# A change to a kernel

A Trainium2 kernel in Tile for eight cores. Each change is traced through the code before it is run; then its result is given, and at the end why.

## The inputs

From the reference program:

~~~python
kernel_name = 'mk_xattn_ffn_d1_seqx_r4_b990bf'
~~~

The reference program's inputs, by name, type and shape, before any split over the cores:

~~~text
x: bfloat16 [4, 512, 512]
ctx_2048: bfloat16 [4, 1024, 512]
L0_xattn_Wq: bfloat16 [512, 512]
L0_xattn_Wg: bfloat16 [512, 512]
L0_xattn_bg: bfloat16 [512]
L0_xattn_Wkv: bfloat16 [1024, 512]
L0_xattn_Wo: bfloat16 [512, 512]
L0_ffn_Wr: bfloat16 [512, 8]
L0_ffn_We: bfloat16 [8, 512, 512]
L0_ffn_be: bfloat16 [8, 512]
~~~

## The kernel

This version passes the check below.

~~~python
import contextlib
from concourse import bass, mybir
from concourse.libnrt import (
    PhysicalAddress,
    get_dma_mask_from_physical,
    logical_to_physical_core_id,
)
BF = mybir.dt.bfloat16
F32 = mybir.dt.float32
AF = mybir.ActivationFunctionType
ALU = mybir.AluOpType
WARM = 16
EPS2_HI = 134.0 * 2.0**-26
def input_shard_spec():
    return {
        "x": (("core_a", "core_b"), "hbm", None),
        "ctx_2048": (("core_a", "core_b"), "hbm", None),
    }
def kernel(tc, ins, outs):
    ET = mybir.EngineType
    with tc.manual_schedule(engines={ET.PE, ET.Activation, ET.DVE, ET.SP, ET.Pool}):
        _body(tc, ins, outs)
def _body(tc, ins, outs):
    nc = tc.nc
    out = outs[0]
    x, ctx = ins["x"], ins["ctx_2048"]
    Wq, Wg, bg = ins["L0_xattn_Wq"], ins["L0_xattn_Wg"], ins["L0_xattn_bg"]
    Wkv, Wo = ins["L0_xattn_Wkv"], ins["L0_xattn_Wo"]
    Wr, We, be = ins["L0_ffn_Wr"], ins["L0_ffn_We"], ins["L0_ffn_be"]
    groups = [list(range(8))]
    with (
        tc.sbuf_pool(name="const", bufs=1) as cp,
        tc.sbuf_pool(name="work", bufs=2) as wp,
        tc.psum_pool(name="ps", bufs=4) as pp,
        contextlib.ExitStack() as es,
    ):
        def mm_tile(shape, name):
            return pp.tile(shape, F32, tag="mm", bufs=4, name=name)
        def tp_tile(shape, name, dt=BF):
            return pp.tile(shape, dt, tag="tp", bufs=2, name=name)
        wkT = cp.tile([128, 4, 512], BF, name="wkT")
        wvT = cp.tile([128, 4, 512], BF, name="wvT")
        wqT = cp.tile([128, 4, 512], BF, name="wqT")
        wgT = cp.tile([128, 4, 512], BF, name="wgT")
        xT = cp.tile([128, 4, 256], BF, name="xT")
        woT = cp.tile([128, 4, 512], BF, name="woT")
        ctxT = cp.tile([128, 4, 512], BF, name="ctxT")
        ctx_sb = cp.tile([128, 4, 512], BF, name="ctx_sb")
        x_sb = cp.tile([128, 2, 512], BF, name="x_sb")
        wo_sb = cp.tile([128, 4, 512], BF, name="wo_sb")
        we_sb = [cp.tile([128, 4, 512], BF, name=f"we_sb{e}") for e in range(8)]
        wr_sb = cp.tile([128, 4, 8], BF, name="wr_sb")
        be_sb = cp.tile([64, 512], BF, name="be_sb")
        bg4 = cp.tile([128, 128], BF, name="bg4")
        gT = cp.tile([64, 128], BF, name="gT")
        def rows(ap):
            return ap.rearrange("(j p) d -> p j d", p=128)
        def load_T(dst, src, r0, r1, d0=0):
            nc.sync.dma_start(out=dst[:, :, d0 : d0 + r1 - r0], in_=src[r0:r1, :], transpose=True)
        ctx_r = rows(ctx[0])
        nc.sync.dma_start(out=ctx_sb[:, 0, :], in_=ctx_r[:, 0, :])
        nc.scalar.dma_start(out=ctx_sb[:, 1, :], in_=ctx_r[:, 1, :])
        load_T(wkT, Wkv, 0, 256)
        load_T(wkT, Wkv, 256, 512, 256)
        load_T(wvT, Wkv, 512, 1024)
        load_T(xT, x[0], 0, 256)
        load_T(wqT, Wq, 0, 512)
        load_T(wgT, Wg, 0, 512)
        load_T(woT, Wo, 0, 512)
        nc.sync.dma_start(out=wo_sb[:], in_=rows(Wo))
        def hold(ld, after, reason):
            tc.add_manual_dep(
                ld.ins, after.ins.name,
                mybir.DependencyInfo(mybir.DependencyClass.Sync, mybir.DependencyReason.DATA), reason=reason)
        def load_expert(e, after=None, j0=0, j1=4):
            ld = nc.sync.dma_start(out=we_sb[e][:, j0:j1, :], in_=rows(We[e])[:, j0:j1, :])
            if after is not None:
                hold(ld, after, "the exchange goes first on the DMA engines")
        ident = cp.tile([128, 128], BF, name="ident")
        ones = cp.tile([128, 128], BF, name="ones")
        mhalf = cp.tile([128, 1], F32, name="mhalf")
        nc.vector.memset(ones[:], 1.0)
        nc.vector.memset(mhalf[:], -0.5)
        nc.gpsimd.affine_select(
            out=ident[:], in_=ones[:], compare_op=ALU.is_equal, fill=0.0, base=0,
            pattern=[[-1, 128]], channel_multiplier=1,
        )
        nc.gpsimd.dma_start(out=ctx_sb[:, 2:4, :], in_=ctx_r[:, 2:4, :])
        bd = cp.tile([128, 4, 128], BF, name="bd")
        ksc = cp.tile([128, 64], BF, name="ksc")
        nc.vector.memset(ksc[:], 0.0)
        nc.vector.memset(bd[:], 0.0)
        eps_p = cp.tile([128, 32], BF, name="eps_p")
        nc.vector.memset(eps_p[:], 0.0)
        nc.vector.memset(eps_p[0:2, :], 2e-6 - EPS2_HI)
        nc.vector.memset(eps_p[0:1, :], EPS2_HI)
        va = [cp.tile([128, 16, 33], BF, name=f"va{s}") for s in range(4)]
        for s in range(4):
            nc.gpsimd.memset(va[s][:, :, 32:33], 1.0)
        nmean_w = cp.tile([128, 128], BF, name="nmean_w")
        nc.vector.memset(nmean_w[:], -1.0 / 512.0)
        wrx = cp.tile([128, 4, 18], BF, name="wrx")
        nc.vector.memset(wrx[:, :, 8:9], 1.0 / 512.0)
        nc.vector.memset(wrx[:, :, 17:18], 0.0)
        nc.gpsimd.memset(be_sb[:], 0.0)
        nc.gpsimd.memset(bg4[:], 0.0)
        nc.gpsimd.memset(gT[:], 0.0)
        nc.sync.dma_start(out=be_sb[0:8, :], in_=be[:, :])
        nc.sync.dma_start(out=be_sb[32:40, :], in_=be[:, :])
        nc.gpsimd.dma_start(out=x_sb[:, 0, :], in_=rows(x[0])[:, 0, :])
        warm = mm_tile([128, 128], "warm")
        for _ in range(WARM):
            nc.tensor.matmul(warm[:], lhsT=ones[:], rhs=ones[:], start=True, stop=True)
        dve_pid = nc.vector.partition_id()
        def evac(eng, dst, src):
            if eng == "v":
                return nc.vector.tensor_copy(out=dst, in_=src)
            return nc.scalar.copy(out=dst, in_=src)
        def transpose_rows(src, dst, eng):
            ps = tp_tile([128, 4, 128], "tp_ps")
            for dt in range(4):
                nc.tensor.transpose(ps[:, dt, :], src[:, dt * 128 : dt * 128 + 128], ident[:])
            return evac(eng, dst, ps[:])
        chunks = [(0, 0, 256), (0, 256, 256), (1, 0, 256), (1, 256, 64), (1, 320, 64), (1, 384, 64), (1, 448, 64)]
        sends = [(0, 0, 256), (1, 0, 256), (2, 0, 128), (2, 128, 128)] + [(c, 0, n) for c, (t, f0, n) in enumerate(chunks) if c > 2]
        mark = cp.tile([128, 1], F32, name="mark")
        kva = cp.tile([128, 8, 132], BF, name="kva")
        allr = [cp.tile([128, 8, n], BF, name=f"allr{c}") for c, (t, f0, n) in enumerate(chunks)]
        kvpool = tc.psum_pool(name="kvpool", bufs=1)
        kp_ = kvpool.__enter__()
        kvps = kp_.tile([128, 4, 33], F32, name="kvps")
        def k_mm(s, kp=None, f0=0, n=512):
            kp = kp or mm_tile([128, 512], "kp")
            for dt in range(4):
                nc.tensor.matmul(
                    kp[:, f0 : f0 + n], lhsT=ctxT[:, dt, s * 128 : s * 128 + 128], rhs=wkT[:, dt, f0 : f0 + n],
                    start=dt == 0, stop=dt == 3)
            return kp
        def k_exp(kp):
            ek = wp.tile([128, 512], BF, name="ek")
            nc.scalar.activation(ek[:], kp[:], AF.Exp)
            return ek
        def k_ev(kp):
            return k_phi(kp, k_exp(kp))
        def k_phi(kp, ek):
            return k_max(kp, k_min(ek))
        def k_min(ek):
            rk = wp.tile([128, 512], BF, name="rk")
            nc.vector.tensor_scalar(out=rk[:], in0=ek[:], scalar1=1.0, scalar2=None, op0=ALU.min)
            return rk
        def k_max(kp, rk):
            kf = wp.tile([128, 512], BF, name="kf", bufs=4)
            nc.vector.scalar_tensor_tensor(out=kf[:], in0=kp[:], scalar=0.0, in1=rk[:], op0=ALU.max, op1=ALU.add)
            return kf
        def v_tile(s, between=None):
            vp = tp_tile([128, 16, 32], "vp3", F32) if s == 3 else mm_tile([128, 16, 32], "vp")
            for dt in range(4):
                if dt == 2 and between is not None:
                    between()
                nc.tensor.matmul(vp[:], lhsT=ctxT[:, dt, s * 128 : s * 128 + 128], rhs=wvT[:, dt, :], start=dt == 0, stop=dt == 3)
            nc.scalar.copy(out=va[s][:, :, 0:32], in_=vp[:])
        def kv_acc(s, kf):
            for g in range(4):
                for j in range(4):
                    h = 4 * g + j
                    nc.tensor.matmul(
                        kvps[32 * j : 32 * j + 32, g, :], lhsT=kf[:, h * 32 : h * 32 + 32], rhs=va[s][:, h, :],
                        start=(s == 0 and g == 0), stop=(s == 3), skip_group_check=True,
                    )
        mv = cp.tile([128, 2, 2], F32, name="mv")
        mr3 = cp.tile([128, 2, 3], BF, name="mr3")
        xcT = cp.tile([128, 4, 256], BF, name="xcT")
        xnT = cp.tile([128, 4, 256], BF, name="xnT")
        sums = cp.tile([128, 2], F32, name="sums")
        nmean = cp.tile([128, 1], F32, name="nmean")
        def mean_parts(t):
            nc.gpsimd.tensor_copy(out=mr3[:, t, 0:1], in_=mv[:, t, 0:1])
            nc.gpsimd.tensor_tensor(out=mr3[:, t, 1:2], in0=mv[:, t, 0:1], in1=mr3[:, t, 0:1], op=ALU.subtract)
        def rstd(t):
            with nc.allow_low_precision("rstd is a matmul operand"):
                nc.gpsimd.tensor_tensor(out=mr3[:, t, 2:3], in0=mv[:, t, 1:2], in1=mhalf[:], op=ALU.pow)
        def stats_dve(t):
            st = wp.tile([128, 6], F32, name="bn_st")
            nc.vector.bn_stats(out=st[:], in_=x_sb[:, t, :])
            nc.vector.bn_aggr(out=mv[:, t, :], in_=st[:])
            mean_parts(t)
            nc.gpsimd.tensor_scalar_add(mv[:, t, 1:2], mv[:, t, 1:2], 1e-5)
            rstd(t)
        def sum_act(t):
            junk = wp.tile([128, 512], BF, name="junk")
            nc.scalar.activation(junk[:], x_sb[:, t, :], AF.Identity, accum_out=sums[:, 0:1])
            nc.gpsimd.tensor_scalar(out=nmean[:], in0=sums[:, 0:1], scalar1=-1.0 / 512.0, scalar2=None, op0=ALU.mult)
            nc.gpsimd.tensor_scalar(out=mv[:, t, 0:1], in0=sums[:, 0:1], scalar1=1.0 / 512.0, scalar2=None, op0=ALU.mult)
            mean_parts(t)
        def var_act(t):
            junk = wp.tile([128, 512], BF, name="junk")
            nc.scalar.activation(junk[:], x_sb[:, t, :], AF.Square, bias=nmean[:], scale=1.0, accum_out=sums[:, 1:2])
            nc.gpsimd.tensor_scalar(
                out=mv[:, t, 1:2], in0=sums[:, 1:2], scalar1=1.0 / 512.0, scalar2=1e-5, op0=ALU.mult, op1=ALU.add)
            rstd(t)
        def spread_mean(t):
            sp = tp_tile([128, 128], "spm", F32)
            for i in range(2):
                nc.tensor.matmul(sp[:], lhsT=mr3[:, t, i : i + 1].to_broadcast([128, 128]), rhs=ident[:], start=i == 0, stop=i == 1)
            return sp
        def spread_rstd(t):
            sp = tp_tile([128, 128], "spr", F32)
            nc.tensor.matmul(sp[:], lhsT=mr3[:, t, 2:3].to_broadcast([128, 128]), rhs=ident[:], start=True, stop=True)
            rb = wp.tile([128, 128], BF, name="rb")
            nc.scalar.copy(out=rb[:], in_=sp[:])
            return rb
        def center_x(t, sp):
            ts = slice(t * 128, t * 128 + 128)
            nc.vector.tensor_tensor(
                out=xcT[:, :, ts], in0=xT[:, :, ts], in1=sp[:].unsqueeze(1).to_broadcast([128, 4, 128]), op=ALU.subtract)
        def normalize(t, rb):
            ts = slice(t * 128, t * 128 + 128)
            (nc.vector if t else nc.gpsimd).tensor_tensor(
                out=xnT[:, :, ts], in0=xcT[:, :, ts], in1=rb[:].unsqueeze(1).to_broadcast([128, 4, 128]), op=ALU.mult)
        transpose_rows(ctx_sb[:, 0, :], ctxT[:, :, 0:128], "v")
        early = transpose_rows(ctx_sb[:, 1, :], ctxT[:, :, 128:256], "a")
        hold(nc.gpsimd.dma_start(out=x_sb[:, 1, :], in_=rows(x[0])[:, 1, :]), early, "the value weights go first on the DMA engines")
        kp0 = k_mm(0, None, 0, 256)
        transpose_rows(ctx_sb[:, 2, :], ctxT[:, :, 256:384], "v")
        kp1 = k_mm(1, None, 0, 256)
        transpose_rows(ctx_sb[:, 3, :], ctxT[:, :, 384:512], "a")
        stats_dve(0)
        kp2 = k_mm(2, None, 0, 256)
        k_mm(0, kp0, 256, 256)
        ek0 = k_exp(kp0)
        kf0 = k_phi(kp0, ek0)
        k_mm(1, kp1, 256, 256)
        ek1 = k_exp(kp1)
        kf1 = k_phi(kp1, ek1)
        nc.gpsimd.dma_start(out=wr_sb[:], in_=rows(Wr))
        sum_act(1)
        k_mm(2, kp2, 256, 256)
        ek2 = k_exp(kp2)
        kf2 = k_phi(kp2, ek2)
        var_act(1)
        nc.gpsimd.dma_start(out=bg4[0:4, :], in_=bg.rearrange("(g p) -> g p", p=128))
        nc.gpsimd.remote_dma_hostgen_rebase()
        kp3 = k_mm(3)
        ek3 = k_exp(kp3)
        spm0 = spread_mean(0)
        rb0 = spread_rstd(0)
        center_x(0, spm0)
        normalize(0, rb0)
        v_tile(0)
        v_tile(1)
        spm1 = spread_mean(1)
        center_x(1, spm1)
        n1 = []
        v_tile(2, lambda: n1.append(spread_rstd(1)))
        rk3 = k_min(ek3)
        normalize(1, n1[0])
        kf3 = k_max(kp3, rk3)
        v_tile(3)
        cps = tp_tile([128, 8], "cps", F32)
        for dt in range(4):
            nc.tensor.matmul(cps[:], lhsT=nmean_w[:], rhs=wr_sb[:, dt, :], start=dt == 0, stop=dt == 3)
        wrc = wp.tile([128, 4, 8], F32, name="wrc")
        nc.vector.tensor_tensor(
            out=wrc[:], in0=wr_sb[:], in1=cps[:].unsqueeze(1).to_broadcast([128, 4, 8]), op=ALU.add)
        nc.vector.tensor_copy(out=wrx[:, :, 0:8], in_=wrc[:])
        nc.vector.tensor_tensor(out=wrx[:, :, 9:17], in0=wrc[:], in1=wrx[:, :, 0:8], op=ALU.subtract)
        qf = cp.tile([128, 4, 256], BF, name="qf")
        th = cp.tile([128, 4, 256], BF, name="th")
        def q_mm(g2, ggs, qp=None):
            qp = qp or mm_tile([128, 2, 256], "qp")
            for gg in ggs:
                g = g2 * 2 + gg
                for dt in range(4):
                    nc.tensor.matmul(qp[:, gg, :], lhsT=wqT[:, dt, g * 128 : g * 128 + 128], rhs=xnT[:, dt, :], start=dt == 0, stop=dt == 3)
            return qp
        def q_exp(qp):
            eq = wp.tile([128, 2, 256], BF, name="eq")
            nc.scalar.activation(eq[:], qp[:], AF.Exp)
            return eq
        def q_phi(g2, qp, eq):
            rq = wp.tile([128, 2, 256], BF, name="rq")
            nc.vector.tensor_scalar(out=rq[:], in0=eq[:], scalar1=1.0, scalar2=None, op0=ALU.min)
            nc.vector.scalar_tensor_tensor(out=qf[:, 2 * g2 : 2 * g2 + 2, :], in0=qp[:], scalar=0.0, in1=rq[:], op0=ALU.max, op1=ALU.add)
        def g_mm(g2, ggs, gp=None):
            gp = gp or mm_tile([128, 2, 256], "gp")
            for gg in ggs:
                for dt in range(4):
                    nc.tensor.matmul(
                        gp[:, gg, :], lhsT=wgT[:, dt, (g2 * 2 + gg) * 128 : (g2 * 2 + gg) * 128 + 128], rhs=xnT[:, dt, :],
                        start=dt == 0, stop=dt == 3)
            return gp
        def g_one(g):
            gp = mm_tile([128, 1, 256], "gp1")
            for dt in range(4):
                nc.tensor.matmul(gp[:, 0, :], lhsT=wgT[:, dt, g * 128 : g * 128 + 128], rhs=xnT[:, dt, :], start=dt == 0, stop=dt == 3)
            return gp
        def g_tanh(g, gp):
            nc.scalar.activation(th[:, g, :], gp[:, g % gp.shape[1], :], AF.Tanh, bias=bgT[:, g : g + 1], scale=0.5)
        woc = cp.tile([128, 4, 512], BF, name="woc")
        def center(g, eng):
            if eng == "a":
                nc.scalar.activation(woc[:, g, :], woT[:, g, :], AF.Identity, bias=ncm[:, g, :], scale=1.0)
            else:
                e = nc.vector if eng == "v" else nc.gpsimd
                e.tensor_scalar(out=woc[:, g, :], in0=woT[:, g, :], scalar1=ws[:, g, 8:9], scalar2=None, op0=ALU.subtract)
        qp0 = q_mm(0, [0, 1])
        eq0 = q_exp(qp0)
        for s, kf in enumerate((kf0, kf1, kf2, kf3)):
            kv_acc(s, kf)
        bgT = cp.tile([128, 4], F32, name="bgT")
        bps = tp_tile([128, 4], "bps", F32)
        nc.tensor.matmul(bps[:], lhsT=bg4[:], rhs=ident[:, 0:4], start=True, stop=True)
        nc.scalar.mul(bgT[:], bps[:], 0.5)
        kvc = cp.tile([128, 4, 33], BF, name="kvc")
        nc.vector.tensor_copy(out=kvc[:], in_=kvps[:])
        kvpool.__exit__(None, None, None)
        cc = es.enter_context(tc.collective(
            replica_groups=groups, shared_outs=[kva[:]] + [a[:, 1:8, :] for a in allr], sems=1 + len(sends)))
        inc = cc.remote_dma_broadcast_einops(
            kva[:], kvc[:].rearrange("p g e -> p (g e)"), remote_sem=cc.sems[0], repeat="R p f -> S p R f")
        sent = nc.gpsimd.memset(mark[:], 0.0)
        cc.wait_inc(cc.sems[0], inc, acquire=[kva[:]])
        load_expert(0, sent)
        for e in range(1, 7):
            load_expert(e)
        qp1 = q_mm(1, [0, 1])
        eq1 = q_exp(qp1)
        q_phi(0, qp0, eq0)
        gp0 = g_mm(0, [0, 1])
        g_tanh(0, gp0)
        g_tanh(1, gp0)
        q_phi(1, qp1, eq1)
        wms = tp_tile([128, 4, 18], "wms", F32)
        for g in range(4):
            for o in range(4):
                nc.tensor.matmul(
                    wms[:, g, :], lhsT=wo_sb[:, o, g * 128 : g * 128 + 128], rhs=wrx[:, o, :],
                    start=g == 0 and o == 0, stop=o == 3, skip_group_check=True)
        kvs = cp.tile([128, 4, 33], BF, name="kvs")
        pair = (dve_pid // 2) * 2
        nc.vector.tensor_tensor(
            out=kvs[:].rearrange("p g e -> p (g e)"), in0=kva[:, bass.ds(pair, 1), :].rearrange("p o f -> p (o f)"),
            in1=kva[:, bass.ds(pair + 1, 1), :].rearrange("p o f -> p (o f)"), op=ALU.add)
        ws = cp.tile([128, 4, 9], F32, name="ws")
        wow = cp.tile([128, 4, 18], BF, name="wow")
        ncm = cp.tile([128, 4, 1], F32, name="ncm")
        nc.vector.tensor_reduce(
            out=ws[:], in_=wms[:].rearrange("p g (k c) -> p g c k", k=2), axis=mybir.AxisListType.X, op=ALU.add)
        for j in range(4):
            p = slice(32 * j, 32 * j + 32)
            nc.vector.tensor_scalar(
                out=ksc[p, j : j + 61 : 20], in0=kvs[p, :, 32:33].rearrange("p g o -> p (g o)"),
                scalar1=2.0, scalar2=None, op0=ALU.mult)
        nc.gpsimd.tensor_scalar(out=ncm[:], in0=ws[:, :, 8:9], scalar1=-1.0, scalar2=None, op0=ALU.mult)
        nc.gpsimd.tensor_copy(out=wow[:, :, 0:9], in_=ws[:])
        nc.gpsimd.tensor_tensor(out=wow[:, :, 9:18], in0=ws[:], in1=wow[:, :, 0:9], op=ALU.subtract)
        center(0, "p")
        for j in range(4):
            p = slice(32 * j, 32 * j + 32)
            evac("vvaa"[j], bd[p, :, 32 * j : 32 * j + 32], kvs[p, :, 0:32])
        gp2, gp3 = g_one(2), g_one(3)
        g_tanh(2, gp2)
        g_tanh(3, gp3)
        center(1, "a")
        oppool = tc.psum_pool(name="oppool", bufs=1)
        op_ = oppool.__enter__()
        ops = [op_.tile([128, 512], F32, name=f"op{t}") for t in range(2)]
        agT = cp.tile([128, 4, 256], BF, name="agT")
        def recip_z():
            dn = tp_tile([128, 2, 16], "dn", F32)
            nc.tensor.matmul(
                dn[:].rearrange("p t h -> p (t h)"), lhsT=ones[:], rhs=eps_p[:], start=True, stop=False, skip_group_check=True)
            for t in range(2):
                for g in range(4):
                    nc.tensor.matmul(
                        dn[:, t, :], lhsT=qf[:, g, t * 128 : t * 128 + 128], rhs=ksc[:, g * 16 : g * 16 + 16],
                        start=False, stop=g == 3, skip_group_check=True)
            zr = wp.tile([128, 2, 16], BF, name="zr")
            with nc.allow_low_precision("z is a matmul operand"):
                nc.vector.reciprocal(out=zr[:], in_=dn[:])
            return zr
        def att_num(t):
            num = mm_tile([128, 4, 128], "num")
            for g in range(4):
                nc.tensor.matmul(num[:, g, :], lhsT=bd[:, g, :], rhs=qf[:, g, t * 128 : t * 128 + 128], start=True, stop=True)
            return num
        def att_gate(t, num):
            tg = wp.tile([128, 4, 128], F32, name="tg")
            for h in range(2):
                hs = slice(2 * h, 2 * h + 2)
                nc.vector.scalar_tensor_tensor(
                    out=tg[:, hs, :], in0=th[:, hs, t * 128 : t * 128 + 128], scalar=1.0, in1=num[:, hs, :], op0=ALU.add, op1=ALU.mult)
            return tg
        def att_zb(t, zr):
            zb = mm_tile([128, 4, 128], "zb")
            for g in range(4):
                for j in range(4):
                    k = 4 * g + j
                    nc.tensor.matmul(
                        zb[32 * j : 32 * j + 32, g, :],
                        lhsT=zr[:, t, k : k + 1].to_broadcast([128, 32]), rhs=ident[:], start=True, stop=True)
            return zb
        def att_z(t, tg, zb):
            for h in range(2):
                hs = slice(2 * h, 2 * h + 2)
                nc.vector.tensor_tensor(out=agT[:, hs, t * 128 : t * 128 + 128], in0=tg[:, hs, :], in1=zb[:, hs, :], op=ALU.mult)
        x2ps = [op[:].rearrange("p (o s) -> p o s", s=128) for op in ops]
        x2Ts, lgs, rss, lgps = {}, {}, {}, {}
        def lg_x(t):
            lgps[t] = tp_tile([128, 18], "lg", F32)
            for dt in range(4):
                nc.tensor.matmul(
                    lgps[t][:], lhsT=xT[:, dt, t * 128 : t * 128 + 128], rhs=wrx[:, dt, :],
                    start=dt == 0, stop=False, skip_group_check=True)
        def lg_a(t):
            for g in range(4):
                nc.tensor.matmul(
                    lgps[t][:], lhsT=agT[:, g, t * 128 : t * 128 + 128], rhs=wow[:, g, :],
                    start=False, stop=g == 3, skip_group_check=True)
        def x_part(t):
            nc.tensor.matmul(
                x2ps[t], lhsT=ident[:], rhs=xcT[:, :, t * 128 : t * 128 + 128], start=True, stop=False, skip_group_check=True)
        def o_proj(t, h):
            for o in range(4):
                for g in (2 * h, 2 * h + 1):
                    nc.tensor.matmul(
                        x2ps[t][:, o, :], lhsT=woc[:, g, o * 128 : o * 128 + 128], rhs=agT[:, g, t * 128 : t * 128 + 128],
                        start=t == 1 and o == 0 and g == 0, stop=g == 3, skip_group_check=True)
        def x2_evac(t):
            x2T = wp.tile([128, 4, 128], BF, name="x2T")
            if t == 0:
                nc.scalar.copy(out=x2T[:], in_=x2ps[t])
            else:
                nc.vector.tensor_tensor(out=x2T[:], in0=x2ps[t], in1=xcT[:, :, t * 128 : t * 128 + 128], op=ALU.add)
            x2Ts[t] = x2T
        def var(t):
            junk = wp.tile([128, 512], BF, name="junk")
            ssq = wp.tile([128, 1], F32, name="ssq")
            nc.scalar.activation(junk[:], ops[t][:], AF.Square, accum_out=ssq[:])
            ve = wp.tile([128, 1], F32, name="bn_ve")
            nc.vector.tensor_scalar(out=ve[:], in0=ssq[:], scalar1=1.0 / 512.0, scalar2=1e-5, op0=ALU.mult, op1=ALU.add)
            rs = wp.tile([128, 1], F32, name="bn_rs")
            nc.gpsimd.tensor_tensor(out=rs[:], in0=ve[:], in1=mhalf[:], op=ALU.pow)
            rss[t] = rs
        def residual(t):
            for o in range(4):
                nc.tensor.matmul(
                    ops[t][:, o * 128 : o * 128 + 128], lhsT=x2Ts[t][:, o, :], rhs=ident[:],
                    start=o == 0, stop=False, skip_group_check=True)
        zr = recip_z()
        num0 = att_num(0)
        tg0 = att_gate(0, num0)
        num1 = att_num(1)
        zb0 = att_zb(0, zr)
        att_z(0, tg0, zb0)
        tg1 = att_gate(1, num1)
        zb1 = att_zb(1, zr)
        x_part(0)
        lg_x(0)
        lg_x(1)
        att_z(1, tg1, zb1)
        center(2, "a")
        center(3, "a")
        o_proj(0, 0)
        o_proj(0, 1)
        lg_a(0)
        x2_evac(0)
        o_proj(1, 0)
        o_proj(1, 1)
        gt = cp.tile([128, 8], F32, name="gt")
        g32 = cp.tile([128, 32], BF, name="g32")
        g32T = cp.tile([128, 32], BF, name="g32T")
        nc.gpsimd.memset(g32[:, 8:14], 0.0)
        def router(t):
            lg = wp.tile([128, 9], F32, name="lgs")
            nc.vector.tensor_reduce(
                out=lg[:], in_=lgps[t].rearrange("p (k c) -> p c k", k=2), axis=mybir.AxisListType.X, op=ALU.add)
            lgs[t] = lg
            lg = lgs[t][:, 0:8]
            m8 = wp.tile([128, 8], F32, name="m8")
            nc.vector.max(out=m8[:], in_=lg)
            lc = wp.tile([128, 8], F32, name="lc")
            nc.vector.tensor_scalar(out=lc[:], in0=lg, scalar1=m8[:, 0:1], scalar2=None, op0=ALU.subtract)
            yield
            nc.vector.memset(m8[:, 2:8], 3.0e38)
            mr = wp.tile([128, 8], F32, name="mr")
            nc.vector.match_replace(out=mr[:], in_to_replace=m8[:], in_values=lg, imm_value=-3.0e38)
            yield
            rs = rss[t]
            ex = wp.tile([128, 8], F32, name="ex")
            nc.scalar.activation(ex[:], lc[:], AF.Exp, scale=rs[:])
            yield
            ge = wp.tile([128, 8], F32, name="ge")
            sm = wp.tile([128, 1], F32, name="sm")
            nc.vector.scalar_tensor_tensor(out=ge[:], in0=mr[:], scalar=-2.9e38, in1=ex[:], op0=ALU.is_lt, op1=ALU.mult, accum_out=sm[:])
            rsm = wp.tile([128, 1], F32, name="rsm")
            nc.vector.reciprocal(out=rsm[:], in_=sm[:])
            if t == 0:
                nc.vector.tensor_scalar(out=gt[:], in0=ge[:], scalar1=rsm[:], scalar2=rs[:], op0=ALU.mult, op1=ALU.mult)
            else:
                nc.vector.tensor_scalar(
                    out=g32[:, 24:32], in0=ge[:], scalar1=rsm[:], scalar2=rs[:], op0=ALU.mult, op1=ALU.mult)
            nc.vector.tensor_scalar(out=g32[:, 16 * t : 16 * t + 8], in0=ge[:], scalar1=rsm[:], scalar2=None, op0=ALU.mult)
            yield
        def bias_acc(t):
            p = slice(32 * t, 32 * t + 32)
            nc.tensor.matmul(ops[t][:], lhsT=gT[p, :], rhs=be_sb[p, :], start=False, stop=False, skip_group_check=True)
        g_dram = nc.dram_tensor([32, 128], BF)
        gbc = cp.tile([128, 8, 128], BF, name="gbc")
        gxs = {}
        gbc0 = cp.tile([128, 2, 128], BF, name="gbc0")
        def spread_gates(c0, n, dst):
            gp = tp_tile([128, n, 128], "gbp", F32)
            for e in range(n):
                nc.tensor.matmul(gp[:, e, :], lhsT=g32[:, c0 + e : c0 + e + 1].to_broadcast([128, 128]), rhs=ident[:], start=True, stop=True)
            nc.scalar.copy(out=dst, in_=gp[:])
        def scale_in(t, e):
            gx = wp.tile([128, 4, 128], BF, name="gx", bufs=12)
            row = gbc0[:, e - 6, :] if t == 0 else gbc[:, e, :]
            (nc.gpsimd if t == 0 or e in (1, 3, 7) else nc.vector).tensor_tensor(
                out=gx[:], in0=x2Ts[t][:], in1=row.unsqueeze(1).to_broadcast([128, 4, 128]), op=ALU.mult)
            gxs[t, e] = gx
        def acc_mm(t, e, f0=0, n=512):
            for dt in range(4):
                nc.tensor.matmul(
                    ops[t][:, f0 : f0 + n], lhsT=gxs[t, e][:, dt, :], rhs=we_sb[e][:, dt, f0 : f0 + n],
                    start=False, stop=(e == 7 and dt == 3), skip_group_check=True)
        res = [a[:, 0, :] for a in allr]
        chain = []
        def exp_mm(e, between=None, at=3):
            ep = mm_tile([128, 512], "ep")
            for dt in range(4):
                if dt == at and between is not None:
                    between()
                nc.tensor.matmul(ep[:], lhsT=x2Ts[0][:, dt, :], rhs=we_sb[e][:, dt, :], start=dt == 0, stop=dt == 3)
            return ep
        def exp_evac(e, ep):
            acc = wp.tile([128, 512], F32, name="acc", bufs=3)
            nc.vector.scalar_tensor_tensor(
                out=acc[:], in0=ep[:], scalar=gt[:, e : e + 1], in1=chain[-1][:], op0=ALU.mult, op1=ALU.add)
            chain.append(acc)
        lg_a(1)
        r0, r1 = router(0), router(1)
        next(r0)
        next(r0)
        x2_evac(1)
        next(r1)
        next(r1)
        residual(0)
        var(0)
        ep0 = exp_mm(0)
        residual(1)
        var(1)
        next(r0)
        next(r1)
        next(r0)
        ep1 = exp_mm(1)
        next(r1)
        ep2 = exp_mm(2)
        acc = wp.tile([128, 512], F32, name="acc", bufs=3)
        nc.gpsimd.tensor_copy(out=g32[:, 14:16], in_=gt[:, 6:8])
        spread_gates(14, 2, gbc0[:])
        nc.scalar.activation(acc[:], ep0[:], AF.Copy, scale=gt[:, 0:1])
        chain.append(acc)
        scale_in(0, 6)
        scale_in(0, 7)
        nc.vector.transpose(out=g32T[:], in_=g32[:])
        nc.sync.dma_start(out=g_dram.rearrange("k (i c) -> i k c", c=32), in_=g32T[:])
        load_expert(7, j1=2)
        load_expert(7, j0=2)
        for t in range(2):
            nc.sync.dma_start(out=gT[32 * t : 32 * t + 8, :], in_=g_dram[16 * t : 16 * t + 8, :])
        nc.sync.dma_start(out=gbc[:, 4:8, :], in_=g_dram[28:32, :].unsqueeze(0).to_broadcast([128, 4, 128]))
        ep3 = exp_mm(3)
        spread_gates(24, 4, gbc[:, 0:4, :])
        scale_in(1, 1)
        scale_in(1, 3)
        exp_evac(1, ep1)
        ep4 = exp_mm(4)
        exp_evac(2, ep2)
        ep5 = exp_mm(5)
        exp_evac(3, ep3)
        acc_mm(0, 6)
        exp_evac(4, ep4)
        scale_in(1, 0)
        exp_evac(5, ep5)
        scale_in(1, 2)
        acc_mm(0, 7)
        scale_in(1, 7)
        bias_acc(0)
        bias_acc(1)
        acc1 = wp.tile([128, 512], F32, name="acc1")
        nc.scalar.activation(acc1[:], ops[1][:], AF.Identity, bias=lgs[1][:, 8:9], scale=1.0)
        def last_res(c):
            f = slice(256 * c, 256 * c + 256)
            nc.vector.scalar_tensor_tensor(
                out=res[c], in0=ops[0][:, f], scalar=lgs[0][:, 8:9], in1=chain[-1][:, f], op0=ALU.add, op1=ALU.add)
        scale_in(1, 4)
        last_res(0)
        last_res(1)
        scale_in(1, 5)
        scale_in(1, 6)
        def last_mm(ep, e, f0, n):
            for dt in range(4):
                nc.tensor.matmul(
                    ep[:], lhsT=gxs[1, e][:, dt, :], rhs=we_sb[e][:, dt, f0 : f0 + n],
                    start=(e == 0 and dt == 0), stop=(e == 7 and dt == 3))
        def last_out(c, f0, n, ep):
            t0 = chunks[c][1] + f0
            nc.vector.tensor_tensor(out=res[c][:, f0 : f0 + n], in0=ep[:], in1=acc1[:, t0 : t0 + n], op=ALU.add)
        epa, epb = mm_tile([128, 128], "epa"), mm_tile([128, 128], "epb")
        for e in range(4):
            last_mm(epa, e, 0, 128)
            last_mm(epb, e, 128, 128)
        for e in range(4, 8):
            last_mm(epa, e, 0, 128)
        last_out(2, 0, 128, epa)
        for e in range(4, 8):
            last_mm(epb, e, 128, 128)
        last_out(2, 128, 128, epb)
        for c in range(3, len(chunks)):
            _, f0, n = chunks[c]
            ep = mm_tile([128, n], "epl")
            for e in range(8):
                last_mm(ep, e, f0, n)
            last_out(c, 0, n, ep)
        for arm in tc.SwitchCoreId([mybir.EngineType.Pool], n=512):
            rank = arm.logical % 8
            root = logical_to_physical_core_id(arm.logical - rank, arm.node_id_4, trn_type="TRN2")
            pa = PhysicalAddress.from_phys(root, node_id=arm.node_id_4)
            if rank:
                mask = get_dma_mask_from_physical(arm.pa.phys, root)
                for i, (c, f0, n) in enumerate(sends):
                    cc.remote_dma(allr[c][:, rank, f0 : f0 + n], res[c][:, f0 : f0 + n], remote_sem=cc.sems[1 + i],
                                  pid=pa.pnc, routing_id=pa.rid, dma_engine_mask=mask)
            else:
                cc.wait_entry_barrier(synchronizes=[a[:, 1:8, :] for a in allr])
                masks = [
                    get_dma_mask_from_physical(
                        logical_to_physical_core_id(arm.logical + r, arm.node_id_4, trn_type="TRN2"), root)
                    for r in range(1, 8)
                ]
                tot = sum(bin(m).count("1") for m in masks)
                for i, (c, f0, n) in enumerate(sends):
                    cc.wait_inc(cc.sems[1 + i], tot, acquire=[allr[c][:, 1:8, f0 : f0 + n]])
        es.close()
        o_r = out.rearrange("b (h t p) f -> p (b h) t f", h=2, t=2, p=128)
        pid = nc.partition_id()
        with tc.If(pid == 0):
            for c, (t, f0, n) in enumerate(chunks):
                nc.sync.dma_start(out=o_r[:, :, t, f0 : f0 + n], in_=allr[c][:])
        oppool.__exit__(None, None, None)
~~~

## The check

Each version is built for the chip and then run in the instruction-level simulator with its race detector on. The run must end, and the outputs must be finite and agree with the reference within bounds. A version can fail by a data race, a semaphore race, a deadlock, NaN or inf, wrong values, a read of memory that it has not written, or a refusal by the build. The simulator fills memory that was never written with NaN and refuses most reads of bytes that still belong to an earlier tile. Tile gives a tile its slot at its first write; tiles of one tag take their slots in the order in which the code first writes them, while other ready work may be reordered; a deadlock over slots is found when the kernel is built.

## Change 1, to the kernel above

~~~diff
--- before.py
+++ after.py
@@ -517,7 +517,7 @@
         def scale_in(t, e):
             gx = wp.tile([128, 4, 128], BF, name="gx", bufs=12)
             row = gbc0[:, e - 6, :] if t == 0 else gbc[:, e, :]
-            (nc.gpsimd if t == 0 or e in (1, 3, 7) else nc.vector).tensor_tensor(
+            (nc.gpsimd if t == 0 or e in (1, 2, 7) else nc.vector).tensor_tensor(
                 out=gx[:], in0=x2Ts[t][:], in1=row.unsqueeze(1).to_broadcast([128, 4, 128]), op=ALU.mult)
             gxs[t, e] = gx
         def acc_mm(t, e, f0=0, n=512):
@@ -568,13 +568,13 @@
         nc.sync.dma_start(out=g_dram.rearrange("k (i c) -> i k c", c=32), in_=g32T[:])
         load_expert(7, j1=2)
         load_expert(7, j0=2)
-        for t in range(2):
-            nc.sync.dma_start(out=gT[32 * t : 32 * t + 8, :], in_=g_dram[16 * t : 16 * t + 8, :])
-        nc.sync.dma_start(out=gbc[:, 4:8, :], in_=g_dram[28:32, :].unsqueeze(0).to_broadcast([128, 4, 128]))
+        nc.sync.dma_start(
+            out=gT[:].rearrange("(t k) c -> t k c", t=2)[:, 0:8, :], in_=g_dram.rearrange("(t k) c -> t k c", t=2)[:, 0:8, :])
+        nc.sync.dma_start(out=gbc[:, 3:8, :], in_=g_dram[27:32, :].unsqueeze(0).to_broadcast([128, 5, 128]))
         ep3 = exp_mm(3)
-        spread_gates(24, 4, gbc[:, 0:4, :])
+        spread_gates(24, 3, gbc[:, 0:3, :])
         scale_in(1, 1)
-        scale_in(1, 3)
+        scale_in(1, 2)
         exp_evac(1, ep1)
         ep4 = exp_mm(4)
         exp_evac(2, ep2)
@@ -584,7 +584,6 @@
         exp_evac(4, ep4)
         scale_in(1, 0)
         exp_evac(5, ep5)
-        scale_in(1, 2)
         acc_mm(0, 7)
         scale_in(1, 7)
         bias_acc(0)
@@ -595,9 +594,10 @@
             f = slice(256 * c, 256 * c + 256)
             nc.vector.scalar_tensor_tensor(
                 out=res[c], in0=ops[0][:, f], scalar=lgs[0][:, 8:9], in1=chain[-1][:, f], op0=ALU.add, op1=ALU.add)
-        scale_in(1, 4)
+        scale_in(1, 3)
         last_res(0)
         last_res(1)
+        scale_in(1, 4)
         scale_in(1, 5)
         scale_in(1, 6)
         def last_mm(ep, e, f0, n):
@@ -648,5 +648,6 @@
         pid = nc.partition_id()
         with tc.If(pid == 0):
             for c, (t, f0, n) in enumerate(chunks):
-                nc.sync.dma_start(out=o_r[:, :, t, f0 : f0 + n], in_=allr[c][:])
+                for r in (slice(0, 1), slice(1, 8)) if c == len(chunks) - 1 else (slice(0, 8),):
+                    nc.sync.dma_start(out=o_r[:, r, t, f0 : f0 + n], in_=allr[c][:, r, :])
         oppool.__exit__(None, None, None)
~~~

### Trace

1. The diff, hunk by hunk.
   - `scale_in`: for t=1 the Pool set becomes e in (1, 2, 7); e=3 moves to `nc.vector`. Buffers `gx`, `gbc`.
   - Gate DMAs: two loads into `gT` become one three-dimensional load; the broadcast load fills `gbc[:, 3:8, :]` from `g_dram[27:32, :]`.
   - `spread_gates(24, 3, gbc[:, 0:3, :])`: one column fewer, tag `tp`.
   - `scale_in(1, 2)` takes the place of `scale_in(1, 3)` after `scale_in(1, 1)`; the later `scale_in(1, 2)` goes.
   - `scale_in(1, 3)` comes before `last_res(0)`; `scale_in(1, 4)` goes after `last_res(1)`.
   - The output store of the last chunk, c=6, is split into ranks 0:1 and 1:8.

2. Is each `gbc` row written under the right index? `router(1)` writes `g32[:, 24:32]`, so column 24+e is the scaled gate of expert e. The DVE transpose works in 32×32 blocks: `g32T` partition 32i+k, column c holds token 32i+c of gate k. The store `k (i c) -> i k c` walks i, then k, then c, so `g_dram[k, 32i+c]` receives it. Row 27 is e=3 and row 31 is e=7. The destination is five rows, 3..7, and the source is five rows, 27..31. `spread_gates(24, 3, ...)` writes e=0, 1, 2 from columns 24, 25, 26. The union is 0..7 with no gap and no overlap, so the row meaning is intact.

3. Does the smaller `gbp` tile change a slot? It is `[128, 3, 128]` fp32, 1536 bytes, against 2048 before. It still takes one PSUM bank in tag `tp`. Each matmul writes its own 128 columns, and the ScalarE copy reads exactly three. No unwritten PSUM word is read.

4. Does the `gx` order upset its slots? First writes run (0,6), (0,7), (1,1), (1,2), (1,0), (1,7), (1,3), (1,4), (1,5), (1,6). That is ten tiles with `bufs=12`, so no slot is reused.

5. Can the engine move make a cycle? Pool now does (1,1), (1,2), (1,7); the first two wait for the ScalarE evacuation and the last for the broadcast DMA. DVE does `exp_evac(4)`, (1,0), `exp_evac(5)`, (1,3), `last_res(0)`, `last_res(1)`, then 4, 5, 6. `scale_in(1, 3)` waits for the SP load, which waits for `g_dram`, which waits for a DVE transpose issued much earlier. PE's `acc_mm(0, 7)` needs `gx` (0,7) and the expert load, neither of them behind (1,3). PE reaches `last_mm` e=3 only after the bias matmuls. No cycle appears. Pool operands are `x2Ts[1]`, `gbc` and `gx`, all SBUF, so the Trainium skill's ban on PSUM for that engine is kept.

6. The output split. For c=0..5 the loop has one trip with `slice(0, 8)`. For c=6 it has two: `[128, 1, 64]` and `[128, 7, 64]`. The source partition dim is `allr[6]` dim 0 in both, and `o_r` is sliced on the same (b h) index, so shapes agree and the rows are disjoint. Rank 0 comes from `last_out(6, 0, 64, ep)`, a DVE write; ranks 1..7 are covered by `acquire=[allr[c][:, 1:8, f0 : f0 + n]]`. Each store keeps its producer.

7. The merged `gT` load. `gT` is `[64, 128]`; `(t k) c -> t k c` with t=2 gives k=32. The slice `[:, 0:8, :]` has shape `[2, 8, 128]`. In flat elements its [step, count] pairs are [4096, 2], [128, 8], [1, 128]. The source `g_dram` is `[32, 128]`, so k=16 there and its pairs are [2048, 2], [128, 8], [1, 128], rows 0..7 and 16..23. Shapes match, and the intended rows are those of the old loop: `g_dram[0:8]` to partitions 0..7 and `g_dram[16:24]` to partitions 32..39.

8. Does the destination address those partitions? Dim 0 selects partitions 0 and 32. Dim 1, with step 128 elements, is a whole row of `gT`, so it is meant to move one partition at a time. The Trainium skill's DMA page (DMA: Bandwidth & Descriptors) warns of an SBUF-side pattern whose non-leading dim steps whole partitions: it builds and runs, yet the DGE takes the partition from dim 0 and applies later steps inside that partition's row. The exemption is a destination walked through a DGE shape register; nothing printed asks for one.

9. Following that reading with numbers: t=0, k=0 lands in partition 0, bytes 0..255 of `gT`, as intended. t=0, k=1 lands in partition 0 at byte 256, past the 256-byte row. t=0, k=7 reaches bytes 1792..2047. For t=1, partition 32 takes k=0 correctly and the other seven spill the same way. Partitions 1..7 and 33..39 stay as `nc.gpsimd.memset(gT[:], 0.0)` left them.

10. What consumes it? `bias_acc(t)` multiplies `gT[p, :]` by `be_sb[p, :]` over partitions 0..31 and 32..63. With seven of eight gate rows zero, only expert 0's bias enters `ops[t]`. Nothing unwritten is read, because the memset covers the tile, so the sum stays finite and lacks the bias of experts 1..7. The spilled 1792 bytes in partitions 0 and 32 would also overwrite whatever lies beyond `gT`; which tile that is cannot be formed from the printed lines.

11. Could the view instead be followed by flat indexing, or split by the builder? A flat reading, partition = t*32 + k, gives the old destinations exactly, and every consumer would then be right. The printed lines do not show which form is used, and the old two-load loop kept each destination to one run of partitions in dim 0. The page's measured statement speaks for misaddressing without a build refusal.

12. Weighing. The gate rows, slots, engine moves and split stores close. The `gT` destination is the one place where a documented rule is broken, on every schedule: a finite loss of bias, with stray writes that might be met first as a race if they strike a live tile. A flat treatment by the simulator would let the version through, so a substantial chance of passing remains. The forecast is wrong values.

Verdict before the run: it gives wrong values (chance of passing: 42 in 100).

### Result

The version read memory that it had not written, or went out of bounds.

~~~text
concourse.bass_interp.WorkerFailure: Worker process crashed during simulation: 1 (exit code 1), 2 (exit code 1), 3 (exit code 1), 4 (exit code 1), 5 (exit code 1), 6 (exit code 1), 7 (exit code 1), 8 (exit code 1)
Worker 1 raised ValueError: gT_126: access pattern [[4096, 2], [1, 1024]] at element offset 0, with 2-byte elements, spans bytes [0, 2048) of each partition, counted from the tensor's first byte there, but the tensor's bytes there are [0, 256). On trn2 a run past the end does not wrap into the next partition: it lands on whatever is allocated after the tensor in the same one. Keep the access inside the tensor, or allocate one tensor that covers the whole range
(The other workers' errors are in this exception's `raised`, and on stderr.)
~~~

## Trying a fix

Steps 8 and 9 found this fault. The message's `[[4096, 2], [1, 1024]]` on `gT_126` is step 7's destination with its two inner dims merged, and its bytes `[0, 2048)` against `[0, 256)` are step 9's spill. Here each destination needs its partitions in dim 0 alone, so two loads are used.

~~~diff
--- before.py
+++ after.py
@@ -569,6 +569,6 @@
         load_expert(7, j1=2)
         load_expert(7, j0=2)
-        nc.sync.dma_start(
-            out=gT[:].rearrange("(t k) c -> t k c", t=2)[:, 0:8, :], in_=g_dram.rearrange("(t k) c -> t k c", t=2)[:, 0:8, :])
+        for t in range(2):
+            nc.sync.dma_start(out=gT[32 * t : 32 * t + 8, :], in_=g_dram[16 * t : 16 * t + 8, :])
         nc.sync.dma_start(out=gbc[:, 3:8, :], in_=g_dram[27:32, :].unsqueeze(0).to_broadcast([128, 5, 128]))
         ep3 = exp_mm(3)
~~~

Each load now writes eight consecutive partitions of `gT`, 256 bytes in each, so no pattern runs past the row and `bias_acc` gets all eight gates. These are the loads of the passing version. What remains is what the early stop may have hidden: the five-row broadcast into `gbc`, the smaller `spread_gates(24, 3, ...)`, the moved `scale_in` calls and the split store of the last chunk. Their rows, slots and producers close on reading, so a pass is likely. Chance of passing: 90 in 100.

The patched version passed the check.

The run confirms that with two loads into `gT` the version ends with outputs in bounds; the patched version was not run on a chip. The patch cures the fault: each load takes its eight partitions from dim 0. It gives up the merging of the two `gT` loads and keeps the five-row `gbc` load, the smaller `spread_gates(24, 3, ...)`, the `scale_in` moves and the split store. Those hunks passed together, none tested alone.

## Why change 1 failed

The deciding rule is in the message, and the Trainium skill's DMA page (DMA: Bandwidth & Descriptors) gives it too: a non-leading dim of an SBUF-side pattern that steps whole partitions is applied inside the row of the partition taken from dim 0. Before the change `out=gT[32 * t : 32 * t + 8, :]` kept all eight partitions in dim 0. By that page such a DMA builds and runs on a chip (not run here), so there it would misplace the gate rows, where the simulator stopped at the access.

The trace in hindsight. The place and the arithmetic were right: steps 8 and 9 hold. The error is in steps 10 and 12, which turned an overrun into an outcome. Step 10 reasoned that "Nothing unwritten is read", and step 12 ranked "a finite loss of bias" first, offering stray writes only as a possible race. That assumed the simulator would carry out an access that leaves its tensor. The check's list of faults does not name an access out of bounds, but the result reports one, met in the simulation ahead of any comparison.

Step 11 was also too generous. It kept a flat reading open, and with it a chance of passing of 42, although the rule quoted in step 8 excludes that reading for an SBUF operand of a DMA unless a shape register walks the destination. Step 12's finding that the gate rows, slots, engine moves and split stores close agrees with the pass of the patched version, which keeps them.

To carry over. For an SBUF-side DMA pattern that no shape register walks, such as a rearranged view, add the bytes that the dims after the first reach to the start offset inside the partition. If the sum passes the tensor's bytes per partition and the inner dims merge into one run, as here, forecast an out-of-bounds access before wrong values.
